# A change to a kernel

A Trainium2 kernel in raw Bass. Each change is traced through the code before it is run; then its result is given, and at the end why.

## The inputs

From the reference program:

~~~python
kernel_name = 'mk_prb_d1_jaxref_r4_de8ee5'
~~~

The reference program's inputs, by name, type and shape:

~~~text
L0_attn_X: float32 [8, 512, 256]
L0_attn_Wq: float32 [16, 256, 128]
L0_attn_bq: float32 [16, 128]
L0_attn_Wk: float32 [16, 256, 128]
L0_attn_bk: float32 [16, 128]
L0_attn_Wv: float32 [16, 256, 64]
L0_attn_bv: float32 [16, 64]
L0_attn_Wo: float32 [1024, 256]
L0_attn_bo: float32 [256]
L0_attn_gamma: float32 [256]
L0_attn_beta: float32 [256]
L0_attn_lam: float32 []
L0_ffn_switch_w: float32 [256, 8]
L0_ffn_switch_b: float32 [8]
L0_ffn_w1: float32 [8, 256, 1024]
L0_ffn_b1: float32 [8, 1024]
L0_ffn_w2: float32 [8, 1024, 256]
L0_ffn_b2: float32 [8, 256]
~~~

## The kernel

This version passes the check below. Parts that the changes do not touch are left out, as marked.

~~~python
from contextlib import ExitStack
import concourse.bass as bass
from concourse import mybir
F32 = mybir.dt.float32
F32R = mybir.dt.float32r
I32 = mybir.dt.int32
U32 = mybir.dt.uint32
ALU = mybir.AluOpType
ACT = mybir.ActivationFunctionType
AXX = mybir.AxisListType.X
P, LOG_P = 128, 7
B, S, E = 8, 512, 256
H, D = 16, 64
T = B * S
NT = T // P
KT = E // P
EPS = 1e-5
SCALE = float(D) ** -0.5
OUT_SCALE = 1.0 - 0.8
NE, F = 8, 1024
FT = F // P
FFN_TILE = 256
PAIR_TILES, HALF_TILES = T // FFN_TILE, NE - 1
FFN_TILES = PAIR_TILES + HALF_TILES
PAIR_SLOTS = PAIR_TILES * FFN_TILE
SLOTS = PAIR_SLOTS + HALF_TILES * P
FS = FFN_TILE // P
PAIRS = H // 2
QT = S // P
# ... lines 30 to 43 left out
MOMENT_STEPS, RECIPROCAL_STEP = 9, 5
def moments_first(nc, step, stats, mom):
    v = nc.vector
    mean, dif, ve, rec = (mom[:, k, :] for k in (0, 2, 3, 4))
    v.tensor_tensor(mean, stats[:, :, 1], stats[:, :, 4], ALU.add)
    v.tensor_tensor(dif, stats[:, :, 1], stats[:, :, 4], ALU.subtract)
    step(v.tensor_tensor(ve, stats[:, :, 2], stats[:, :, 5], ALU.add))
    v.tensor_scalar(mean, mean, 0.5, None, ALU.mult)
    v.tensor_scalar(dif, dif, 0.5, None, ALU.mult)
    step(v.tensor_scalar(ve, ve, 1.0 / E, EPS, ALU.mult, ALU.add))
    step(v.tensor_tensor(dif, dif, dif, ALU.mult))
    step(v.tensor_tensor(ve, ve, dif, ALU.add))
    step(v.reciprocal(rec, ve))
def moments_second(nc, dve, step, mom, s_root, roots):
    v = nc.vector
    rstd, dif, ve, root = (mom[:, k, :] for k in (1, 2, 3, 5))
    dve.wait_ge(s_root, roots)
    step(v.tensor_tensor(dif, root, root, ALU.mult))
    step(v.tensor_tensor(dif, dif, ve, ALU.mult))
    step(v.tensor_scalar(dif, dif, -0.5, 1.5, ALU.mult, ALU.add))
    step(v.tensor_tensor(rstd, root, dif, ALU.mult))
GROUP = 2 * P
GROUPS = T // GROUP
TURNS = ((0, 2), (2, 9), (9, 16))
# ... lines 68 to 75 left out
def front_stage(nc, ins, wp_d, xn_d, oW_d, oP_d, consts, slot_u, prob, tile_expert, token, ahead, s_ost):
    with ExitStack() as ctx:
        def sb(name, shape, dt=F32):
            return ctx.enter_context(nc.sbuf_tensor(name, shape, dt))
        def ps(name, shape):
            return ctx.enter_context(nc.psum_tensor(name, shape, F32))
        def sem(name):
            return ctx.enter_context(nc.semaphore(name))
# ... lines 84 to 121 left out
        moment_tiles, (ex,) = then([(f"stats{i}", [P, c, 6], F32) for i, c in enumerate(counts)]
                                + [(f"mom{i}", [P, 7, c], F32) for i, c in enumerate(counts)],
                                [("e", [P, EX, 2, S], F32)])
        stats, mom = moment_tiles[0:len(TURNS)], moment_tiles[len(TURNS):]
# ... lines 126 to 128 left out
        (xin,), pTs = then([("xin", [P, NT, E], F32)],
# ... lines 130 to 145 left out
        s_const, s_sw, s_bias = sem("n_const"), sem("n_sw"), sem("n_bias")
        s_x = [sem(f"n_x{n}") for n in range(GROUPS)]
        s_xst, s_stat, s_m, s_root, s_xn = sem("n_xst"), sem("n_stat"), sem("n_mom"), sem("n_root"), sem("n_xn")
        s_xnd = sem("n_xnd")
        s_xtr, s_xT, s_swhi, s_swlo = sem("n_xtr"), sem("n_xT"), sem("n_swhi"), sem("n_swlo")
        s_raw, s_rawv = [sem(f"w_raw{a}") for a in range(2)], [sem(f"w_rawv{a}") for a in range(2)]
        s_wvhi, s_wvlo = sem("w_vhi"), sem("w_vlo")
        s_wqs = sem("w_qs")
        s_wqhi, s_wqlo, s_wst = sem("w_qhi"), sem("w_qlo"), [sem(f"w_st{j}") for j in range(2)]
        s_ones, s_slots, s_hot, s_table, s_token, s_hot_dve = (sem(f"r_{x}") for x in ("ones", "slots", "hot", "table", "token", "hot_dve"))
        s_marks = sem("r_marks")
        s_lg, s_rd, s_re, s_rank, s_route = sem("r_lg"), sem("r_dve"), sem("r_exp"), sem("r_rank"), sem("r_route")
        s_w, s_wv = [sem(f"a_w{j}") for j in range(2)], [sem(f"a_wv{a}") for a in range(2)]
        s_dup = [[sem(f"a_dup{j}{u}") for u in range(2)] for j in range(2)]
        s_xhi, s_xlo = sem("a_xhi"), sem("a_xlo")
        s_proj, s_hi, s_lo, s_vp, s_v = sem("a_proj"), sem("a_hi"), sem("a_lo"), sem("a_vp"), sem("a_v")
        s_score, s_max, s_exp = sem("a_score"), sem("a_max"), sem("a_exp")
        s_rec, s_e2, s_comb = sem("a_rec"), sem("a_e2"), sem("a_comb")
        s_tr, s_pT, s_pv, s_ohi, s_o = sem("a_tr"), sem("a_pT"), sem("a_pv"), sem("a_ohi"), sem("a_o")
        s_lam, s_bq = sem("a_lam"), sem("a_bq")
# ... lines 166 to 190 left out
        def one_hot(engine, c, s_done):
            engine.tensor_scalar(low_hot_of(c), marks[:, 0:P], line[:, c:c + 1], None, ALU.is_equal)
            engine.tensor_scalar(high_hot[:, c, :], marks[:, M_HIGH:M_HIGH + SC], column[:, c:c + 1],
                                 consts[:, C_TOKEN + c:C_TOKEN + c + 1], ALU.is_equal, ALU.mult).then_inc(s_done, 1)
# ... lines 195 to 214 left out
        def normed(n):
            if n in ACT_GROUPS:
                return s_xn, 2 * ACT_GROUPS.index(n) + 2
            return s_xnd, 2 * DVE_GROUPS.index(n) + 2
# ... lines 219 to 223 left out
        def _(sp):
# ... lines 225 to 293 left out
            for n in range(9, GROUPS):
# ... lines 295 to 342 left out
        def _(pool):
            def split_x(quarter):
# ... lines 345 to 351 left out
                nc.gpsimd.tensor_tensor(xl[:, :, quarter * P:(quarter + 1) * P], x, hi.bitcast(F32), ALU.subtract
                                        ).then_inc(s_xlo, 1)
            def low_v(pair):
                pool.wait_ge(s_wvhi, pair + 1)
                nc.gpsimd.tensor_tensor(wv_of(pair, 1), wv_of(pair, 1, wv_raw), wv_of(pair, 0).bitcast(F32),
                                        ALU.subtract).then_inc(s_wvlo, 1)
            def store_xn(n):
                pool.wait_ge(*normed(n))
                pool.dma_start(xn_v[n], xin[:, 2 * n:2 * n + 2, :]).then_inc(s_xst, 16)
            def low_qk(pair, half):
                pool.wait_ge(s_wqhi, 2 * pair + half + 1)
                j, a, b = pair % 2, half * HALF, (half + 1) * HALF
                nc.gpsimd.tensor_tensor(w[j][:, 1, a:b], raw[j][:, a:b], w[j][:, 0, a:b].bitcast(F32),
                                        ALU.subtract).then_inc(s_wqlo, 1)
            for e in range(NE):
                last_op = nc.gpsimd.memset(weight[:, e:e + 1], float(NE - e))
            last_op.then_inc(s_ones, 1)
            low_qk(0, 0)
            pool.wait_ge(s_xhi, 1)
            nc.gpsimd.tensor_tensor(xl[:, :, 0:S], xT[:, :, 0:S], xh[0][:, :, :].bitcast(F32), ALU.subtract
# ... lines 372 to 375 left out
            nc.gpsimd.tensor_tensor(wv[0][:, 1, :, 2 * P:WVC], sw[:, :, :], wv[0][:, 0, :, 2 * P:WVC].bitcast(F32),
                                    ALU.subtract).then_inc(s_swlo, 1)
# ... lines 378 to 382 left out
            for n in range(7, GROUPS):
                store_xn(n)
            for g in range(STEPS):
# ... lines 386 to 391 left out
                nc.gpsimd.tensor_scalar(e2, e2, rrec[:, g % 4, 1:2], lam[:, 0:1], ALU.mult, ALU.mult).then_inc(s_e2, 1)
# ... lines 393 to 416 left out
            for s in range(FS):
                ahead.gather(pool, 1, s)
        @block.scalar
        def _(act):
# ... lines 421 to 435 left out
            def root(i):
                act.wait_ge(s_m, FIRST_SHIFT * i + RECIPROCAL_STEP)
                nc.scalar.activation(mom[i][:, 5, :], mom[i][:, 4, :], ACT.Sqrt).then_inc(s_root, 1)
            def normalise(n):
                i = turn_of(n)
                act.wait_ge(s_m, FIRST_SHIFT * (i + 1))
                for s in range(2):
                    c = 2 * (n - TURNS[i][0]) + s
                    tile = xin[:, 2 * n + s, :]
                    nc.scalar.activation(tile, tile, ACT.Identity, bias=mom[i][:, 6, c:c + 1],
                                         scale=mom[i][:, 1, c:c + 1]).then_inc(s_xn, 1)
# ... lines 447 to 460 left out
            def copy_pT(g):
                pair, st = g // TPP, g % TPP
                act.wait_ge(s_tr, g + 1)
                if g == 0:
                    act.wait_ge(s_xst, 16 * GROUPS)
# ... lines 466 to 477 left out
            root(0)
# ... lines 479 to 490 left out
            root(1)
# ... lines 492 to 503 left out
            root(2)
# ... lines 505 to 514 left out
            for n in range(11, GROUPS):
                evacuate(n)
            for g in range(STEPS):
# ... lines 518 to 525 left out
                for m in range(2):
# ... lines 527 to 533 left out
                    nc.scalar.activation(ex[:, g % EX, m, :], p_score[g % 2][:, m, :], ACT.Exp,
                                         bias=nmax[:, g % 2, m:m + 1],
                                         accum_out=rsum[:, g % 4, m:m + 1]).then_inc(s_exp, 1)
# ... lines 537 to 572 left out
        def _(dve):
            vec = nc.vector
            done = {i: 0 for i in range(len(TURNS))}
            def step_of(i):
                def step(ins_):
                    done[i] += 1
                    ins_.then_inc(s_m, 1)
                    dve.wait_ge(s_m, FIRST_SHIFT * i + done[i])
                return step
            def statistics(i):
                a, b = TURNS[i]
                for n in range(a, b):
                    dve.wait_ge(s_x[n], 16)
                    for s in range(2):
                        vec.bn_stats(stats[i][:, 2 * (n - a) + s, :], xin[:, 2 * n + s, :]).then_inc(s_stat, 1)
                dve.wait_ge(s_stat, 2 * b)
                moments_first(nc, step_of(i), stats[i], mom[i])
            def shift_and_scale(i):
                step = step_of(i)
                moments_second(nc, dve, step, mom[i], s_root, i + 1)
                step(vec.scalar_tensor_tensor(out=mom[i][:, 6, :], in0=mom[i][:, 0, :], scalar=-1.0,
                                              in1=mom[i][:, 1, :], op0=ALU.mult, op1=ALU.mult))
            def normalise(n):
                i = turn_of(n)
                for s in range(2):
                    c = 2 * (n - TURNS[i][0]) + s
                    tile = xin[:, 2 * n + s, :]
                    vec.tensor_scalar(tile, tile, mom[i][:, 0, c:c + 1], mom[i][:, 1, c:c + 1],
                                      ALU.subtract, ALU.mult).then_inc(s_xnd, 1)
            def routing():
                done = [0]
                def step(ins_):
                    done[0] += 1
                    ins_.then_inc(s_rd, 1)
                def ready():
                    dve.wait_ge(s_rd, done[0])
                dve.wait_ge(s_lg, NT)
                step(vec.tensor_reduce(col[:, :], lg[:, :, :], AXX, ALU.max))
                yield
                ready()
                step(vec.tensor_tensor(lg[:, :, :], lg[:, :, :], col[:, :].unsqueeze(2).to_broadcast(tne),
                                       ALU.subtract))
# ... lines 615 to 619 left out
                step(vec.tensor_reduce(den[:, :], exr[:, :, :], AXX, ALU.add))
                yield
                ready()
                step(vec.reciprocal(prob[:, :], den[:, :]))
                yield
                dve.wait_ge(s_ones, 2)
                step(vec.tensor_tensor(exr[:, :, :], oh[:, :, :], weight[:, :].unsqueeze(1).to_broadcast(tne),
                                       ALU.mult))
                yield
                ready()
                step(vec.tensor_reduce(col[:, :], exr[:, :, :], AXX, ALU.max))
                yield
                ready()
                step(vec.tensor_tensor(oh[:, :, :], exr[:, :, :], col[:, :].unsqueeze(2).to_broadcast(tne),
                                       ALU.is_equal))
                yield
                assert done[0] == ONEHOT
                dve.wait_ge(s_rank, 1)
                cnt = pC.rearrange("p t e -> p e t")
                for e in range(NE):
                    last_op = vec.tensor_tensor_scan(inc[:, e, :], ones[:, 0:NT], cnt[:, e, :], 0.0,
                                                     ALU.mult, ALU.add)
                step(last_op)
                yield
                ready()
                step(vec.tensor_tensor(exc[:, :, :], inc[:, :, :], cnt, ALU.subtract))
                yield
                ready()
                step(vec.tensor_tensor(lg[:, :, :], pR, exc[:, :, :].rearrange("p e t -> p t e"), ALU.add))
# ... lines 649 to 652 left out
                step(vec.tensor_tensor(units_of, count.to_broadcast(eu),
                                       marks[:, M_UNIT:M_PAIR].unsqueeze(1).to_broadcast(eu), ALU.is_gt))
                yield
                ready()
                step(vec.tensor_reduce(units[:, :], units_of, AXX, ALU.add))
                yield
                ready()
                step(vec.tensor_tensor(pairs_of, count.to_broadcast(ep),
# ... lines 661 to 663 left out
                step(vec.tensor_reduce(pairs[:, :], pairs_of, AXX, ALU.add))
                yield
                ready()
                step(vec.tensor_tensor_scan(pair_end[:, :], ones[:, 0:NE], pairs[:, :], 0.0, ALU.mult, ALU.add))
# ... lines 668 to 671 left out
                step(vec.tensor_tensor(pair_base[:, :], pair_end[:, :], pairs[:, :], ALU.subtract))
                yield
                ready()
                step(vec.scalar_tensor_tensor(out=less[:, :], in0=pair_base[:, :], scalar=float(PAIR_TILES),
                                              in1=pair_stop[:, :], op0=ALU.min, op1=ALU.subtract))
                yield
                ready()
                step(vec.scalar_tensor_tensor(out=singles[:, :], in0=less[:, :], scalar=float(FS), in1=units[:, :],
                                              op0=ALU.mult, op1=ALU.add))
# ... lines 681 to 685 left out
                step(vec.tensor_tensor_scan(single_end[:, :], ones[:, 0:NE], singles[:, :], 0.0, ALU.mult, ALU.add))
                yield
                step(vec.tensor_scalar(limit[:, :], less[:, :], -float(FFN_TILE), None, ALU.mult))
                yield
                ready()
                step(vec.tensor_tensor(single_at[:, :], single_end[:, :], singles[:, :], ALU.subtract))
                yield
                ready()
                step(vec.tensor_scalar(single_at[:, :], single_at[:, :], float(P), float(PAIR_SLOTS), ALU.mult, ALU.add))
                yield
                ready()
                step(vec.tensor_tensor(single_at[:, :], single_at[:, :], limit[:, :], ALU.subtract))
                yield
                ready()
                step(vec.scalar_tensor_tensor(out=shift[:, :], in0=pair_base[:, :], scalar=float(FFN_TILE),
                                              in1=single_at[:, :], op0=ALU.mult, op1=ALU.subtract))
                yield
                ready()
                step(vec.tensor_tensor(exr[:, :, :], lg[:, :, :], limit[:, :].unsqueeze(1).to_broadcast(tne), ALU.is_lt))
                yield
                ready()
                step(vec.tensor_tensor(exr[:, :, :], exr[:, :, :], shift[:, :].unsqueeze(1).to_broadcast(tne), ALU.mult))
                yield
                step(vec.tensor_tensor(lg[:, :, :], lg[:, :, :], single_at[:, :].unsqueeze(1).to_broadcast(tne), ALU.add))
                yield
                ready()
                step(vec.tensor_tensor(lg[:, :, :], lg[:, :, :], exr[:, :, :], ALU.add))
                yield
                ready()
                step(vec.tensor_tensor(lg[:, :, :], lg[:, :, :], oh[:, :, :], ALU.mult))
                yield
                ready()
                step(vec.tensor_reduce(col[:, :], lg[:, :, :], AXX, ALU.add))
# ... lines 719 to 729 left out
                vec.scalar_tensor_tensor(out=line[:, :], in0=column[:, :], scalar=-float(P), in1=col[:, :],
                                         op0=ALU.mult, op1=ALU.add).then_inc(s_slots, 1)
                yield
                for ends, a, b in ((pair_end, 0, PAIR_TILES), (single_end, PAIR_TILES, FFN_TILES)):
                    fe = [P, b - a, NE]
                    step(vec.tensor_tensor(past[:, a:b, :], ends[:, :].unsqueeze(1).to_broadcast(fe),
                                           consts[:, C_T + a:C_T + b].unsqueeze(2).to_broadcast(fe), ALU.is_le))
                    yield
                ready()
                step(vec.tensor_reduce(te_f[:, :], past, AXX, ALU.add))
# ... lines 740 to 746 left out
            def low_part(pair, what):
# ... lines 748 to 751 left out
                vec.scalar_tensor_tensor(out=parts[what[0]][u][:, 1, :], in0=bank_of(pair, what)[:, :], scalar=b,
                                         in1=parts[what[0]][u][:, 0, :].bitcast(F32),
                                         op0=ALU.add, op1=ALU.subtract).then_inc(s_lo, 1)
            def add_bv(n):
# ... lines 756 to 759 left out
                rows = bv[:, 2 * P * (it % QT):2 * P * (it % QT + 1)]
                banks = v_banks(n)
                if not with_logits(n):
                    vec.tensor_tensor(v[it % 2][:, 2 * half:2 * half + 2, :],
                                      banks[0][0].rearrange("p (t d) -> p t d", d=2 * P),
                                      rows.unsqueeze(1).to_broadcast([P, 2, 2 * P]), ALU.add).then_inc(s_v, 1)
                    return
                for s, (bank, o) in enumerate(banks):
                    t = n // PAIRS * QT + 2 * half + s
                    vec.tensor_tensor(lg[:, t, :], bank[:, 2 * P:WVC], swb[:, :], ALU.add).then_inc(s_lg, 1)
                    last_op = vec.tensor_tensor(v[it % 2][:, 2 * half + s, :], bank[:, 0:2 * P], rows, ALU.add)
                last_op.then_inc(s_v, 1)
            def reciprocals(g):
                dve.wait_ge(s_exp, 2 * g + 2)
                vec.reciprocal(rrec[:, g % 4, :], rsum[:, g % 4, :]).then_inc(s_rec, 1)
            def combine(g):
# ... lines 776 to 779 left out
                vec.scalar_tensor_tensor(out=pm[:, g % 4, :], in0=ex[:, g % EX, 0, :], scalar=rrec[:, g % 4, 0:1],
                                         in1=ex[:, g % EX, 1, :], op0=ALU.mult, op1=ALU.add).then_inc(s_comb, 1)
            def low_o(pair):
                dve.wait_ge(s_ohi, parted(pair))
                vec.tensor_tensor(oT[:, 1, :], p_pv[:, :], oT[:, 0, :].bitcast(F32), ALU.subtract
                                  ).then_inc(s_o, 1)
# ... lines 786 to 792 left out
            vec.tensor_scalar(bias[:, :, 0:2], bias[:, :, 0:2], SCALE, None, ALU.mult).then_inc(s_bq, 1)
            vec.tensor_scalar(lam[:, :], lam[:, :], -1.0, None, ALU.mult).then_inc(s_lam, 1)
# ... lines 795 to 800 left out
            for n in range(9, GROUPS):
# ... lines 802 to 805 left out
            for g in range(STEPS):
# ... lines 807 to 810 left out
                vec.tensor_reduce(nmax[:, g % 2, :], p_score[g % 2][:, :, :], AXX, ALU.max,
# ... lines 812 to 821 left out
                if st == 2 and pair >= 2 and not whole(pair - 2):
                    low_o(pair - 2)
# ... lines 824 to 835 left out
            assert next(route_on, "over") == "over"
# ... lines 837 to 840 left out
            def w1_low(n):
                for k in range(KT):
                    dve.wait_ge(ahead.s_w1hi, KT * n + k + 1)
                    w1p = ahead.tiles["w1p"][n]
                    vec.tensor_tensor(w1p[:, 1, k, :], ahead.tiles["w1"][n][:, k, :], w1p[:, 0, k, :].bitcast(F32),
                                      ALU.subtract).then_inc(ahead.s_w1lo, 1)
            w1_low(0)
            low_o(NPAIRS - 2)
            dve.wait_ge(ahead.s_xhi, 1)
            vec.tensor_tensor(ahead.xsp[0][:, 1, :, :], ahead.p_x[0][:, :, :], ahead.xsp[0][:, 0, :, :].bitcast(F32),
                              ALU.subtract).then_inc(ahead.s_xlo, 1)
            w1_low(1)
        @block.tensor
        def _(pe):
            def transpose_x(n):
                pe.wait_ge(*normed(n))
                if n >= 4:
                    pe.wait_ge(s_xT, n - 3)
                for k in range(KT):
                    for s in range(2):
                        last_op = nc.tensor.transpose(pX[n % 4][:, k, s * P:(s + 1) * P],
                                                      xin[:, 2 * n + s, k * P:(k + 1) * P], ident)
                last_op.then_inc(s_xtr, 1)
# ... lines 864 to 869 left out
            def project(pair, what):
# ... lines 871 to 894 left out
                for k in range(KT):
                    for c, (a, b) in enumerate(((0, 0), (0, 1), (1, 0))):
                        last_op = nc.tensor.matmul(bank[:, :], weights(j, a, what[0], u, k), x_part(batch, b, k, 0, S),
                                                   start=(k == 0 and c == 0), stop=(k == KT - 1 and c == 2))
                last_op.then_inc(s_proj, 1)
            def values(n):
# ... lines 901 to 913 left out
                for s, (bank, o) in enumerate(v_banks(n)):
                    c = (2 * half + s) * P
                    for k in range(KT):
                        for i, (a, b) in enumerate(((0, 0), (0, 1), (1, 0))):
                            last_op = nc.tensor.matmul(bank[:, o:o + columns], x_part(batch, a, k, c, c + P),
                                                       wv[it % 2][:, b, k, 0:columns],
                                                       start=(k == 0 and i == 0), stop=(k == KT - 1 and i == 2))
                last_op.then_inc(s_vp, 1)
            def scores(g):
# ... lines 923 to 928 left out
                for m in range(2):
                    for part in range(2):
                        last_op = nc.tensor.matmul(p_score[g % 2][:, m, :],
                                                   qs[j][u][:, m, qt * P:(qt + 1) * P], ks[j][u][:, m, part, :],
                                                   start=(part == 0), stop=(part == 1))
                last_op.then_inc(s_score, 1)
            def transposes(g):
# ... lines 936 to 940 left out
                for k in range(QT):
                    last_op = nc.tensor.transpose(p_tr[:, k, :], pm[:, g % 4, k * P:(k + 1) * P], ident)
                last_op.then_inc(s_tr, 1)
            def times_v(pair, key_tiles):
# ... lines 945 to 952 left out
                for k in key_tiles:
                    for u in range(2):
                        c = j * P + u * D
                        last_op = nc.tensor.matmul(p_pv[u * D:(u + 1) * D, :], v[it % 2][:, k, c:c + D],
                                                   pT[j][u][:, k, :], start=(k == 0), stop=(k == QT - 1))
                if key_tiles[-1] == QT - 1:
                    last_op.then_inc(ahead.s_last_pv if pair == NPAIRS - 1 else s_pv, 1)
            def find_tokens(quarter):
# ... lines 961 to 965 left out
                for c in range(NT // 4 * quarter, NT // 4 * (quarter + 1)):
                    last_op = nc.tensor.matmul(p_token, low_hot_of(c), high_hot[:, c, :],
                                               start=(c == 0), stop=(c == NT - 1))
                if quarter == 3:
                    last_op.then_inc(s_table, 1)
            def first_transposes():
                pe.wait_ge(s_token, 1)
                pe.wait_ge(ahead.landed["xs"][0], 16 * FS)
                for k in range(KT):
                    for s in range(FS):
                        last_op = nc.tensor.transpose(ahead.p_x[0][:, k, s * P:(s + 1) * P],
                                                      ahead.tiles["xs"][0][s][:, k * P:(k + 1) * P], ident)
                last_op.then_inc(ahead.s_tr, 1)
# ... lines 979 to 989 left out
            for n in range(11, GROUPS):
                transpose_x(n)
            pe.wait_ge(s_xT, GROUPS)
# ... lines 993 to 1019 left out
class Ahead:
    def __init__(self, nc, ins, xn_d, tile_expert, token, oT, warm, sem):
        sems = {k: [sem(f"f_{k}{j}") for j in range(2)] for k in ("xs", "w1", "w2", "b1", "b2")}
        self.oT, self.warm = oT, warm
        self.s_tr, self.s_xhi, self.s_xlo = sem("f_tr"), sem("f_xhi"), sem("f_xlo")
        self.s_w1hi, self.s_w1lo = sem("f_w1hi"), sem("f_w1lo")
        self.s_last_pv, self.s_last_hi, self.s_last_lo = sem("a_last_pv"), sem("a_last_hi"), sem("a_last_lo")
        self.nc, self.ins, self.xn_d, self.tile_expert, self.token, self.landed = nc, ins, xn_d, tile_expert, token, sems
        self.rest = [P, FS * 2 * E + 2 * FT + 2 * E]
        self.p_last = None
        with ExitStack() as early:
            def two(name, shape, dt=F32):
                return [early.enter_context(nc.sbuf_tensor(f"{name}_{j}", shape, dt)) for j in range(2)]
            self.tiles = {"w1p": two("w1p", [P, 2, KT, F], F32R), "w1": two("w1", [P, KT, F]),
                          "w2": two("w2", [P, FT, E])}
            self.tiles["xs"] = [two(f"xs{j}", [P, E]) for j in range(FS)]
            self.tiles["b1"], self.tiles["b2"] = two("b1", [P, FT]), two("b2", [P, E])
            two("w2p_place", [P, 2, FT, E])
            self.xsp = two("xsp", [P, 2, KT, FFN_TILE], F32R)
        with ExitStack() as early:
            for bank in range(6):
                early.enter_context(nc.psum_tensor(f"bank{bank}", [P, S], F32))
            self.p_x = [early.enter_context(nc.psum_tensor(f"p_x{j}", [P, KT, FFN_TILE], F32)) for j in range(2)]
# ... lines 1043 to 1050 left out
    def gather(self, pool, n, s):
        c = n * FS + s if n < PAIR_TILES else PAIR_TILES * (FS - 1) + n
        pool.indirect_dma_start(
            out=self.tiles["xs"][n % 2][s][:, :], out_offset=None, in_=self.xn_d,
            in_offset=bass.IndirectOffsetOnAxis(ap=self.token[:, c:c + 1], axis=0)
        ).then_inc(self.landed["xs"][n % 2], 16)
def ffn_and_output_stage(nc, ins, ys_d, oW_d, oP_d, consts, tile_expert, slot_u, prob, ahead, s_oT, out):
    with ExitStack() as ctx:
        def sb(name, shape, dt=F32):
            return ctx.enter_context(nc.sbuf_tensor(name, shape, dt))
        def ps(name, shape):
            return ctx.enter_context(nc.psum_tensor(name, shape, F32))
        def sem(name):
# ... lines 1064 to 1069 stand in the diff
            with ExitStack() as early:
                was = [early.enter_context(nc.sbuf_tensor(*x)) for x in first]
            return was, [ctx.enter_context(nc.sbuf_tensor(*x)) for x in second]
        w1p, w1, w2, b1, b2, xs = (ahead.tiles[k] for k in ("w1p", "w1", "w2", "b1", "b2", "xs"))
        sb("w1p_home", [P, 2, KT, F])
        op0 = sb("op0", o_shape, F32R)
        of = [sb(f"of{c}", [P, WHOLE, G]) for c in range(2)]
        sb("of_home", [P, 2 * (KT * F - WHOLE * G)])
        op1 = sb("op1", o_shape, F32R)
        sb("loads_home", ahead.rest)
        w2p = [sb(f"w2p_{j}", [P, 2, FT, E], F32R) for j in range(2)]
        xsp, p_x = ahead.xsp, ahead.p_x
        sb("xsp_home", [P, 2, 2, KT, FFN_TILE])
        (h,), acc = then([("h", [P, HG, 2, FFN_TILE], F32)], [(f"acc{r}", [P, 2, E], F32) for r in range(R)])
        hp0 = sb("hp0", [P, 2, FT, FFN_TILE], F32R)
        (hp1,), (op2,) = then([("hp1", [P, 2, FT, FFN_TILE], F32R)], [("op2", o_shape, F32R)])
        hp, op = [hp0, hp1], [op0, op1, op2]
        y = [sb(f"y{j}", [P, FS, E]) for j in range(2)]
        wo, wop = sb("wo", [P, PAIRS, E]), sb("wop", [P, 2, PAIRS, E], F32R)
        BO_LOW = 32
        rows, bo_rows, bop = sb("rows", [P, 3, E]), sb("bo_rows", [P, E]), sb("bop", [P, E], F32R)
        ones, ones_r = sb("out_ones", [P, P]), sb("ones_r", [P, P], F32R)
# ... lines 1092 to 1099 stand in the diff
        p_o = p_x + [ps(f"p_o{a}", [P, 2, E]) for a in range(2)]
        ps("p_x_home", [P, 2 * S])
        def sems(name):
            return [sem(f"{name}{j}") for j in range(2)]
        s_xs, s_w1, s_w2, s_b1, s_b2 = (ahead.landed[k] for k in ("xs", "w1", "w2", "b1", "b2"))
# ... lines 1105 to 1114 stand in the diff
        s_hhi, s_hlo = sem("f_hhi"), sem("f_hlo")
        s_w2hi, s_w2lo, s_w2lo_dve = sem("f_w2hi"), sem("f_w2lo"), sem("f_w2lo_dve")
        ident = consts[:, C_ID:C_ID + P]
        ys_v = ys_d[0:PAIR_SLOTS, :].rearrange("(n s p) e -> n p s e", s=FS, p=P)
        THREE = ((0, 0), (0, 1), (1, 0))
        X_AT, HALF_F = 1, FT // 2
        LOOPED = FFN_TILES - 1
        LOOP_END = PAIR_TILES // 2 - 2
        assert LOOPED % 2 == 0 and PAIR_TILES % 2 == 0
        def op_free(engine, n):
# ... lines 1125 to 1131 left out
            else:
                engine.wait_ge(s_oy, n - OPS + 1)
        class Turn:
            def __init__(self, n, j, half, exact):
# ... lines 1136 to 1138 left out
                self.fs, self.fs_next, self.fs_before = (width(n + d) if exact else FS for d in (0, 1, -1))
# ... lines 1140 to 1163 left out
        def _(sp):
# ... lines 1165 to 1186 left out
            def store(n, j, fs):
                sp.wait_ge(s_yb, n + 1)
                if fs == 1:
                    a = PAIR_SLOTS + (n - PAIR_TILES) * P
                    sp.dma_start(ys_d[a:a + P, :], y[j][:, 0, :]).then_inc(s_st[j], 16)
                else:
                    sp.dma_start(ys_v[bass.ds(n, 1)].rearrange("a p s e -> (a p) s e"), y[j][:, :, :]
                                 ).then_inc(s_st[j], 16)
# ... lines 1195 to 1198 left out
            def load_x(n):
                if n >= R:
                    sp.wait_ge(s_out, 2 * (n - R) + 2)
                sp.dma_start(x[n % R][:, :, :], x_v[n]).then_inc(s_x[n % R], 16)
# ... lines 1203 to 1207 left out
            def load_parts(n):
                op_free(sp, n)
                for c in range(2):
                    sp.dma_start(op[n % OPS][:, c, WHOLE:PAIRS, :].bitcast(F32), oP_v[:, c, :, n * G:(n + 1) * G]
                                 ).then_inc(s_op[n % OPS], 16)
            def first_of_output():
                sp.dma_start(wo[:, :, :], ins["wo"]).then_inc(s_wo, 16)
                sp.dma_start(rows[:, :, :], ins["out_rows"]).then_inc(s_rows_in, 16)
                sp.wait_ge(s_oT, 16 * B * PAIRS)
                for n in range(R):
# ... lines 1218 to 1228 left out
            def store_out(n):
                sp.wait_ge(s_out, 2 * n + 2)
                sp.dma_start(out_v[n], acc[n % R][:, :, :]).then_inc(s_ost[n % R], 16)
            for n in range(GROUPS):
                if n + OPS < GROUPS:
                    load_whole(n + OPS)
                    load_parts(n + OPS)
                if n >= 2:
                    store_out(n - 2)
                    if n - 2 + R < GROUPS:
                        load_x(n - 2 + R)
            store_out(GROUPS - 2)
            store_out(GROUPS - 1)
            for r in range(R):
                sp.wait_ge(s_ost[r], 16 * (GROUPS // R))
            sp.wait_ge(s_st[0], 16 * (LOOPED // 2 + 1))
            sp.wait_ge(s_st[1], 16 * (LOOPED // 2))
        @block.gpsimd
        def _(pool):
# ... lines 1248 to 1253 left out
            for n in range(FFN_TILES):
# ... lines 1255 to 1260 left out
                nc.gpsimd.tensor_tensor(w2p[j][:, 1, 0:f, :], w2[j][:, 0:f, :], w2p[j][:, 0, 0:f, :].bitcast(F32),
                                        ALU.subtract).then_inc(s_w2lo, 1)
            def add_beta(n):
                pool.wait_ge(s_x[n % R], 16 * (n // R + 1))
                nc.gpsimd.tensor_tensor(x[n % R][:, :, :], x[n % R][:, :, :],
                                        beta.unsqueeze(1).to_broadcast([P, 2, E]), ALU.add).then_inc(s_xb, 1)
            def fetch(n):
                r = n % R
                if n >= R:
                    pool.wait_ge(s_base, 2 * (n - R) + 2)
# ... lines 1271 to 1277 left out
            for n in range(R):
                add_beta(n)
            pool.wait_ge(s_st[0], 16 * (LOOPED // 2 + 1))
            pool.wait_ge(s_st[1], 16 * (LOOPED // 2))
            for n in range(GROUPS):
                fetch(n)
                if n >= R:
                    add_beta(n)
        @block.scalar
        def _(act):
# ... lines 1288 to 1292 left out
            def body(t):
# ... lines 1294 to 1297 left out
                for g in range(HG):
# ... lines 1299 to 1307 left out
                    if g == X_AT and t.first():
                        x_high(1, 1, True, FS)
                if t.has(1) and not t.first():
                    x_high(n + 1, 1 - j, not t.after(1), t.fs_next)
                if not t.first():
                    act.wait_ge(s_w2[j], 16 * (t.half + 1))
                    nc.scalar.copy(w2p[j][:, 0, :, :], w2[j][:, :, :]).then_inc(s_w2hi, 1)
                if t.exact and n == 1:
                    act.wait_ge(ahead.s_last_pv, 1)
# ... lines 1317 to 1325 stand in the diff
                act.wait_ge(s_bo, 2)
                nc.scalar.copy(bop[:, :], bo_rows[:, :]).then_inc(s_wohi, 1)
            def high_o(n):
                act.wait_ge(s_of[n % 2], 16 * (n // 2 + 1))
                op_free(act, n)
                nc.scalar.copy(op[n % OPS][:, 0, 0:WHOLE, :], of[n % 2][:, :, :]).then_inc(s_ohi, 1)
            turns(body, after_third=output_weights)(act)
# ... lines 1333 to 1344 stand in the diff
            def x_low(n, j, fs):
                dve.wait_ge(s_xhi, n + 1)
                v.tensor_tensor(xsp[j][:, 1, :, 0:fs * P], p_x[j][:, :, 0:fs * P],
                                xsp[j][:, 0, :, 0:fs * P].bitcast(F32), ALU.subtract).then_inc(s_xlo, 1)
            def w1_high(n, j, half, k, fresh):
                if k == 0:
                    dve.wait_ge(s_w1[j], 16 * (half + 1))
                    if not fresh:
                        dve.wait_ge(s_h, HG * (n - 1))
                v.tensor_copy(w1p[j][:, 0, k, :], w1[j][:, k, :]).then_inc(s_w1hi, 1)
            def w1_low(n, j, k):
                dve.wait_ge(s_w1hi, KT * n + k + 1)
                v.tensor_tensor(w1p[j][:, 1, k, :], w1[j][:, k, :], w1p[j][:, 0, k, :].bitcast(F32),
                                ALU.subtract).then_inc(s_w1lo, 1)
            def add_b2(n, j, half, fresh, fs):
                dve.wait_ge(s_y, n + 1)
                dve.wait_ge(s_b2[j], 16 * (half + 1))
                if not fresh:
                    dve.wait_ge(s_st[j], 16 * half)
                v.tensor_tensor(y[j][:, 0:fs, :], p_y[j][:, 0:fs, :],
                                b2[j][:, :].unsqueeze(1).to_broadcast([P, fs, E]), ALU.add).then_inc(s_yb, 1)
            def body(t):
                n, j = t.n, t.j
                if t.first():
# ... lines 1369 to 1371 left out
                    v.tensor_tensor(w2p[0][:, 1, :, :], w2[0][:, :, :], w2p[0][:, 0, :, :].bitcast(F32), ALU.subtract
# ... lines 1373 to 1378 left out
                for g in range(HG):
# ... lines 1380 to 1382 left out
                    v.tensor_tensor(hp[j][:, 1, 2 * g:2 * g + 2, 0:t.fs * P], h[:, g, :, 0:t.fs * P],
                                    hp[j][:, 0, 2 * g:2 * g + 2, 0:t.fs * P].bitcast(F32), ALU.subtract
                                    ).then_inc(s_hlo, 1)
                    if g == X_AT and t.first():
                        x_low(1, 1, FS)
# ... lines 1388 to 1393 left out
                    x_low(n + 1, 1 - j, t.fs_next)
                if t.exact and n == 1:
                    dve.wait_ge(ahead.s_last_hi, 1)
                    v.tensor_tensor(ahead.oT[:, 1, :], ahead.p_last[:, :], ahead.oT[:, 0, :].bitcast(F32), ALU.subtract
                                    ).then_inc(ahead.s_last_lo, 1)
                if t.after(1):
                    add_b2(n - 1, 1 - j, t.half_before, not t.after(3), t.fs_before)
            assert HG == 2 * KT
# ... lines 1402 to 1408 stand in the diff
                                bop[BO_LOW:BO_LOW + 1, :].bitcast(F32), ALU.subtract).then_inc(s_bo, 1)
                v.tensor_tensor(wop[:, 1, :, :], wo[:, :, :], wop[:, 0, :, :].bitcast(F32), ALU.subtract
                                ).then_inc(s_wolo, 1)
            def low_o(n):
                dve.wait_ge(s_ohi, n + 1)
                v.tensor_tensor(op[n % OPS][:, 1, 0:WHOLE, :], of[n % 2][:, :, :],
                                op[n % OPS][:, 0, 0:WHOLE, :].bitcast(F32), ALU.subtract).then_inc(s_olo, 1)
            turns(body, after_third=output_weights)(dve)
            dve.wait_ge(s_w2hi, FFN_TILES)
            v.tensor_tensor(w2p[0][:, 1, HALF_F:FT, :], w2[0][:, HALF_F:FT, :], w2p[0][:, 0, HALF_F:FT, :].bitcast(F32),
                            ALU.subtract).then_inc(s_w2lo_dve, 1)
            for n in range(OPS):
                low_o(n)
            add_b2(FFN_TILES - 1, 0, LOOPED // 2, False, 1)
            def base(n):
                r = n % R
                dve.wait_ge(s_ff[r], 32 * (n // R + 1))
                dve.wait_ge(s_xb, n + 1)
                for s in range(2):
# ... lines 1428 to 1476 stand in the diff
                pe.wait_ge(s_xs[j], 16 * FS * (half + 1) if fs == FS else 16 * (PAIR_TILES // 2 * (FS - 1) + half + 1))
                if not fresh:
                    pe.wait_ge(s_xlo, n - 1)
                for k in range(KT):
                    for s in range(fs):
                        last_op = nc.tensor.transpose(p_x[j][:, k, s * P:(s + 1) * P],
                                                      xs[j][s][:, k * P:(k + 1) * P], ident)
                last_op.then_inc(s_tr, 1)
            def hidden(t):
# ... lines 1486 to 1488 left out
                for g in range(HG):
                    if t.after(1) or g >= 2:
                        pe.wait_ge(s_gelu, (n * HG + g - 1) * 2)
                    for f in range(2 * g, 2 * g + 2):
                        for k in range(KT):
                            for c, (a, b) in enumerate(THREE):
                                last_op = nc.tensor.matmul(
# ... lines 1496 to 1498 left out
                    last_op.then_inc(s_h, 1)
                    if g == X_AT and t.first():
                        transposes(1, 1, 0, True, FS)
            def outputs(n, j, fresh, fs):
# ... lines 1503 to 1506 left out
                for s in range(fs):
                    for f in range(FT):
                        for c, (a, b) in enumerate(THREE):
                            last_op = nc.tensor.matmul(
                                p_y[j][:, s, :], hp[j][:, a, f, s * P:(s + 1) * P], w2p[j][:, b, f, :],
                                start=(f == 0 and c == 0), stop=(f == FT - 1 and c == 2))
                last_op.then_inc(s_y, 1)
# ... lines 1514 to 1518 left out
                    outputs(t.n - 1, 1 - t.j, not t.after(3), t.fs_before)
            turns(body)(pe)
            pe.wait_ge(s_w2lo_dve, 1)
            outputs(FFN_TILES - 1, 0, False, 1)
            pe.wait_ge(s_wohi, 4)
            pe.wait_ge(s_wolo, 1)
            for n in range(GROUPS):
                c, r = n % OPS, n % R
# ... lines 1527 to 1533 stand in the diff
                        for i, (e, f) in enumerate(THREE):
                            last_op = nc.tensor.matmul(
                                p_o[r][:, s, :], op[c][:, e, k, s * P:(s + 1) * P], wop[:, f, k, :],
                                start=False, stop=(k == PAIRS - 1 and i == 2))
                last_op.then_inc(s_oy, 1)
def build(nc, ins, out):
    wp_d = nc.dram_tensor("weight_parts_scratch", [PAIRS, P, 2, WPAIR], F32).ap()
    xn_d = nc.dram_tensor("xn_scratch", [T, E], F32).ap()
    ys_d = nc.dram_tensor("ys_scratch", [SLOTS, E], F32).ap()
    oW_d = nc.dram_tensor("oT_whole_scratch", [WHOLE, P, T], F32).ap()
    oP_d = nc.dram_tensor("oT_parts_scratch", [PAIRS - WHOLE, P, 2, T], F32).ap()
    with ExitStack() as ctx:
        def sb(name, shape, dt=F32):
            return ctx.enter_context(nc.sbuf_tensor(name, shape, dt))
# ... lines 1548 to 1553 left out
        ahead = Ahead(nc, ins, xn_d, tile_expert, token, oT, warm, lambda name: ctx.enter_context(nc.semaphore(name)))
        front_stage(nc, ins, wp_d, xn_d, oW_d, oP_d, consts, slot_u, prob, tile_expert, token, ahead, s_oT)
        ffn_and_output_stage(nc, ins, ys_d, oW_d, oP_d, consts, tile_expert, slot_u, prob, ahead, s_oT, out)
def kernel(L0_attn_X, L0_attn_Wq, L0_attn_bq, L0_attn_Wk, L0_attn_bk, L0_attn_Wv, L0_attn_bv, L0_attn_Wo,
# ... lines 1558 to 1577 left out
    arrays = {
        "x": a(L0_attn_X).reshape(T, E),
# ... lines 1580 to 1590 left out
        "w2": a(L0_ffn_w2).reshape(NE, FT, P, E).transpose(0, 2, 1, 3),
        "b1": a(L0_ffn_b1).reshape(NE, FT, P).transpose(0, 2, 1),
        "b2": np.broadcast_to(a(L0_ffn_b2)[:, None, :], (NE, P, E)),
        "wo": a(L0_attn_Wo).reshape(PAIRS, P, E).transpose(1, 0, 2),
# ... lines 1595 to 1599 left out
    out = nc.dram_tensor("out", [T, E], F32, kind="ExternalOutput").ap()
    build(nc, ins, out)
    r = run_bass_kernel_spmd(nc, [{"in_" + k: x for k, x in arrays.items()}], core_ids=[0])
    return r.results[0]["out"].reshape(B, S, E)
~~~

## The check

Each version is built for the chip and then run in the instruction-level simulator with its race detector on. The run must end, and the outputs must be finite and agree with the reference within bounds. A version can fail by a data race, a semaphore race, a deadlock, NaN or inf, wrong values, a read of memory that it has not written, or a refusal by the build. The simulator fills memory that was never written with NaN and refuses most reads of bytes that still belong to an earlier tile.

## Change 1, to the kernel above

~~~diff
--- before.py
+++ after.py
@@ -1064,6 +1064,8 @@
             return ctx.enter_context(nc.semaphore(name))
         HG = FT // 2
         G, R, GROUPS = 2 * P, 4, T // (2 * P)
+        OUT_TURNS = [(n, n + 1) for n in range(0, GROUPS - 2, 2)] + [(GROUPS - 2,), (GROUPS - 1,)]
+        STEPS_OF_TURN = 6
         OPS = 3
         o_shape = [P, 2, PAIRS, G]
         def then(first, second):
@@ -1092,8 +1094,9 @@
         gamma, beta = rows[:, 1, :], rows[:, 2, :]
         x = [sb(f"x{r}", [P, 2, E]) for r in range(R)]
         ff = [[sb(f"ff{r}{s}", [P, E]) for s in range(2)] for r in range(R)]
-        ostats = [sb(f"ostats{a}", [P, 4, 6]) for a in range(2)]
+        squares = [y[1][:, s, :] for s in range(FS)]
         mom = [sb(f"omom{a}", [P, 6, 4]) for a in range(2)]
+        wo_mean, bo_mean = sb("wo_mean", [P, PAIRS]), sb("bo_mean", [P, 1])
         warm = ahead.warm
         p_h = [ps(f"p_h{a}", [P, 2, FFN_TILE]) for a in range(2)]
         p_y = [ps(f"p_y{j}", [P, FS, E]) for j in range(2)]
@@ -1105,10 +1108,11 @@
         s_st = sems("f_st")
         s_wo, s_rows_in, s_ones, s_scaled = sem("o_wo"), sem("o_rows"), sem("o_ones"), sem("o_scaled")
         s_wohi, s_wolo, s_bo = sem("o_wohi"), sem("o_wolo"), sem("o_bo")
+        s_mean, s_centred = sem("o_mean"), sem("o_centred")
         s_op, s_of = [sem(f"o_op{c}") for c in range(OPS)], [sem(f"o_of{c}") for c in range(2)]
         s_ohi, s_olo = sem("o_hi"), sem("o_lo")
         s_x, s_ff, s_ost = ([sem(f"o_{w}{r}") for r in range(R)] for w in ("x", "ff", "st"))
-        s_oy, s_bn, s_d, s_root = sem("o_y"), sem("o_bn"), sem("o_d"), sem("o_root")
+        s_oy, s_sq, s_d, s_root = sem("o_y"), sem("o_sq"), sem("o_d"), sem("o_root")
         s_xb, s_base, s_t, s_out = sem("o_xb"), sem("o_base"), sem("o_t"), sem("o_out")
         s_h, s_gelu, s_y, s_yb = sem("f_h"), sem("f_gelu"), sem("f_y"), sem("f_yb")
         s_tr, s_xhi, s_xlo, s_w1hi, s_w1lo = ahead.s_tr, ahead.s_xhi, ahead.s_xlo, ahead.s_w1hi, ahead.s_w1lo
@@ -1317,9 +1321,8 @@
                     act.wait_ge(s_oT, 16 * (B * PAIRS - 1))
                     nc.scalar.copy(ahead.oT[:, 0, :], ahead.p_last[:, :]).then_inc(ahead.s_last_hi, 1)
             def output_weights():
-                act.wait_ge(s_wo, 16)
+                act.wait_ge(s_centred, 2)
                 nc.scalar.copy(wop[:, 0, :, :], wo[:, :, :]).then_inc(s_wohi, 1)
-                act.wait_ge(s_rows_in, 16)
                 nc.scalar.copy(bop[:, :], rows[:, 0, :]).then_inc(s_wohi, 1)
                 act.wait_ge(s_ones, 1)
                 nc.scalar.copy(ones_r[:, :], ones[:, :]).then_inc(s_wohi, 1)
@@ -1333,12 +1336,25 @@
             for n in range(OPS):
                 high_o(n)
             nc.scalar.activation(warm[:, :], consts[:, 0:4], ACT.Sqrt)
-            for q in range(GROUPS // 2):
-                for n in (2 * q + OPS, 2 * q + OPS + 1):
-                    if n < GROUPS:
-                        high_o(n)
-                act.wait_ge(s_d, MOMENT_STEPS * q + RECIPROCAL_STEP)
-                nc.scalar.activation(mom[q % 2][:, 5, :], mom[q % 2][:, 4, :], ACT.Sqrt).then_inc(s_root, 1)
+            def square(n, i, k):
+                act.wait_ge(s_oy, n + 1)
+                if n == 0:
+                    act.wait_ge(s_st[1], 16 * (LOOPED // 2))
+                for s in range(2):
+                    if n >= 1:
+                        act.wait_ge(s_sq, 2 * n + s - 1)
+                    nc.scalar.activation(squares[s], p_o[n % R][:, s, :], ACT.Square,
+                                         accum_out=mom[i % 2][:, 0, 2 * k + s:2 * k + s + 1]).then_inc(s_sq, 1)
+            def root(i, c):
+                act.wait_ge(s_d, STEPS_OF_TURN * i + 2)
+                nc.scalar.activation(mom[i % 2][:, 3, 0:c], mom[i % 2][:, 2, 0:c], ACT.Sqrt).then_inc(s_root, 1)
+            for i, groups in enumerate(OUT_TURNS):
+                for k, n in enumerate(groups):
+                    square(n, i, k)
+                    if n == groups[-1]:
+                        root(i, 2 * len(groups))
+                    if n + OPS < GROUPS:
+                        high_o(n + OPS)
         @block.vector
         def _(dve):
             v = nc.vector
@@ -1402,7 +1418,19 @@
             def output_weights():
                 dve.wait_ge(s_rows_in, 16)
                 v.tensor_scalar(rows[:, 1:3, :], rows[:, 1:3, :], OUT_SCALE, None, ALU.mult).then_inc(s_scaled, 1)
+                dve.wait_ge(s_wo, 16)
+                v.tensor_reduce(wo_mean[:, :], wo[:, :, :], AXX, ALU.add).then_inc(s_mean, 1)
+                v.tensor_reduce(bo_mean[:, :], rows[:, 0, :], AXX, ALU.add).then_inc(s_mean, 1)
+                dve.wait_ge(s_mean, 2)
+                v.tensor_scalar(wo_mean[:, :], wo_mean[:, :], 1.0 / E, None, ALU.mult).then_inc(s_mean, 1)
+                v.tensor_scalar(bo_mean[:, :], bo_mean[:, :], 1.0 / E, None, ALU.mult).then_inc(s_mean, 1)
+                dve.wait_ge(s_mean, 4)
+                v.tensor_tensor(wo[:, :, :], wo[:, :, :], wo_mean[:, :].unsqueeze(2).to_broadcast([P, PAIRS, E]),
+                                ALU.subtract).then_inc(s_centred, 1)
+                v.tensor_scalar(rows[:, 0, :], rows[:, 0, :], bo_mean[:, 0:1], None, ALU.subtract
+                                ).then_inc(s_centred, 1)
                 dve.wait_ge(s_wohi, 2)
+                dve.wait_ge(s_centred, 2)
                 dve.wait_ge(s_ones, 2)
                 v.tensor_copy(bo_rows[0:1, :], bop[0:1, :].bitcast(F32)).then_inc(s_bo, 1)
                 v.tensor_tensor(bo_rows[BO_LOW:BO_LOW + 1, :], rows[BO_LOW:BO_LOW + 1, 0, :],
@@ -1428,49 +1456,53 @@
                     v.scalar_tensor_tensor(out=x[r][:, s, :], in0=ff[r][s][:, :],
                                            scalar=prob[:, 2 * n + s:2 * n + s + 1], in1=x[r][:, s, :],
                                            op0=ALU.mult, op1=ALU.add).then_inc(s_base, 1)
-            def normed(n):
-                r, m = n % R, mom[n // 2 % 2]
+            def times_gamma(n):
+                r = n % R
+                dve.wait_ge(s_sq, 2 * n + 2)
                 if n >= R:
                     dve.wait_ge(s_ost[r], 16 * (n // R))
-                for s in range(2):
-                    k = 2 * (n % 2) + s
-                    v.scalar_tensor_tensor(out=acc[r][:, s, :], in0=p_o[r][:, s, :], scalar=m[:, 0, k:k + 1],
-                                           in1=gamma, op0=ALU.subtract, op1=ALU.mult).then_inc(s_t, 1)
-            def result(n):
-                r, m = n % R, mom[n // 2 % 2]
-                dve.wait_ge(s_t, 2 * n + 2)
+                v.tensor_tensor(acc[r][:, :, :], p_o[r][:, :, :], gamma.unsqueeze(1).to_broadcast([P, 2, E]), ALU.mult
+                                ).then_inc(s_t, 1)
+            def result(n, m, k):
+                r = n % R
+                dve.wait_ge(s_t, n + 1)
                 dve.wait_ge(s_base, 2 * n + 2)
                 for s in range(2):
-                    k = 2 * (n % 2) + s
-                    v.scalar_tensor_tensor(out=acc[r][:, s, :], in0=acc[r][:, s, :], scalar=m[:, 1, k:k + 1],
+                    v.scalar_tensor_tensor(out=acc[r][:, s, :], in0=acc[r][:, s, :],
+                                           scalar=m[:, 5, 2 * k + s:2 * k + s + 1],
                                            in1=x[r][:, s, :], op0=ALU.mult, op1=ALU.add).then_inc(s_out, 1)
-            for q in range(GROUPS // 2):
-                a = q % 2
+            for i, groups in enumerate(OUT_TURNS):
+                m = mom[i % 2]
+                total, ve, rec, near, dif, rstd = (m[:, row, 0:2 * len(groups)] for row in range(6))
                 done = [0]
                 def step(ins_):
                     done[0] += 1
                     ins_.then_inc(s_d, 1)
-                    dve.wait_ge(s_d, MOMENT_STEPS * q + done[0])
-                    if done[0] == RECIPROCAL_STEP:
-                        if 2 * q + OPS < GROUPS:
-                            low_o(2 * q + OPS)
-                        base(2 * q)
-                        base(2 * q + 1)
-                for c in range(2):
-                    n = 2 * q + c
-                    dve.wait_ge(s_oy, n + 1)
-                    for s in range(2):
-                        last_op = v.bn_stats(ostats[a][:, 2 * c + s, :], p_o[n % R][:, s, :])
-                    last_op.then_inc(s_bn, 1)
-                dve.wait_ge(s_bn, 2 * q + 2)
-                moments_first(nc, step, ostats[a], mom[a])
-                moments_second(nc, dve, step, mom[a], s_root, q + 1)
-                for c in range(2):
-                    normed(2 * q + c)
-                if 2 * q + OPS + 1 < GROUPS:
-                    low_o(2 * q + OPS + 1)
-                for c in range(2):
-                    result(2 * q + c)
+                    dve.wait_ge(s_d, STEPS_OF_TURN * i + done[0])
+                last = groups[-1]
+                for n in groups[:-1]:
+                    times_gamma(n)
+                    if n > 0:
+                        base(n)
+                    if n + OPS < GROUPS:
+                        low_o(n + OPS)
+                dve.wait_ge(s_sq, 2 * last + 2)
+                step(v.tensor_scalar(ve, total, 1.0 / E, EPS, ALU.mult, ALU.add))
+                step(v.reciprocal(rec, ve))
+                times_gamma(last)
+                if i == 0:
+                    base(0)
+                base(last)
+                if last + OPS < GROUPS:
+                    low_o(last + OPS)
+                dve.wait_ge(s_root, i + 1)
+                step(v.tensor_tensor(dif, near, near, ALU.mult))
+                step(v.tensor_tensor(dif, dif, ve, ALU.mult))
+                step(v.tensor_scalar(dif, dif, -0.5, 1.5, ALU.mult, ALU.add))
+                step(v.tensor_tensor(rstd, near, dif, ALU.mult))
+                assert done[0] == STEPS_OF_TURN
+                for k, n in enumerate(groups):
+                    result(n, m, k)
         @block.tensor
         def _(pe):
             def transposes(n, j, half, fresh, fs):
@@ -1527,7 +1559,7 @@
                 pe.wait_ge(s_op[c], 32 * (n // OPS + 1))
                 pe.wait_ge(s_olo, n + 1)
                 if n >= R:
-                    pe.wait_ge(s_t, 2 * (n - R) + 2)
+                    pe.wait_ge(s_t, n - R + 1)
                 for s in range(2):
                     nc.tensor.matmul(p_o[r][:, s, :], ones_r[:, :], bop[:, :], start=True, stop=False)
                     for k in range(PAIRS):
~~~

### Trace

1. The diff in order.
   - New `OUT_TURNS`, `STEPS_OF_TURN = 6`.
   - `ostats` goes. `squares` aliases `y[1]`. New `wo_mean` [P,8] and `bo_mean` [P,1].
   - New `s_mean`, `s_centred`; `s_bn` becomes `s_sq`.
   - ACT `output_weights` waits on `s_centred` instead of `s_wo` and `s_rows_in`.
   - ACT's output loop gains `square` (p_o to y[1], accumulator to mom row 0) and a new `root`.
   - DVE `output_weights` centres `wo` and row 0 of `rows`.
   - DVE's output loop is rewritten: `times_gamma`, `result`, six steps.
   - PE waits for `s_t` at `n - R + 1`.

2. Turns: T = 4096, so GROUPS = 16. `range(0, 14, 2)` gives (0,1) to (12,13), then (14,) and (15,), nine turns. Each group appears once, in order.

3. Arithmetic. The old code took bn_stats of `p_o` alone. The projection is o·Wo + bo, whose mean over E is o·mean(Wo) + mean(bo). `wo_mean` reduces each [pair, E] row along E and is scaled by 1/256, likewise `bo_mean`. With both subtracted, the row mean of `p_o` is zero up to rounding. Then total/E + EPS is the biased variance plus epsilon. The refinement near·(1.5 − 0.5·near²·ve) is the old one. `acc = p_o·gamma`, then ·rstd + x, equals the old formula.

4. Do the centred weights reach all users? DVE waits for `s_rows_in` 16 and `s_wo` 16, reduces (s_mean 2), waits, scales (4), waits, subtracts with `s_centred` reaching 2. ACT waits for 2 before copying `wop` and `bop`, so the two removed DMA waits are carried by DVE's waits. DVE itself waits for `s_centred` 2 before the low parts. `s_wohi` still totals 4 for PE. Both high and low parts are of centred data.

5. Could the new ACT wait on DVE close a cycle? Both run `output_weights` after the third turn. ACT already waited there for `s_bo` 2 from DVE, and DVE for `s_wohi` 2 from ACT. The centring on DVE needs only two DMAs, both already needed at this point. No new cycle shows.

6. `squares` on `y[1]`: the stores read it. FFN_TILES = 16 + 7 = 23, LOOPED = 22; odd tiles 1 to 21 are 11 stores, 176. `square(0)` waits for `s_st[1]` 16·11 = 176, the full total. The last tile, 22, uses y[0]. Each store waited for `s_yb`, so DVE's writes are ordered too.

7. Rewrites of `squares`: at n = 1, s = 0 the wait is 1, the completion of (0,0); s = 1 waits for 2, that of (0,1). At n = 15 the waits are 29 and 30, exactly the previous writers. Same-engine overwrites are thus waited for.

8. mom reuse. ACT's square in turn i writes row 0 of mom[i%2]. The last reader is DVE's first step in turn i−2, s_d = 6(i−2)+1. ACT has already passed `root(i-1)`, which waited for 6(i−1)+2, larger. Row 3, read by steps 3 and 6 of turn i−2, is covered by the same wait. Columns: turns of two groups use 0 to 3, of one group 0 to 1, within [P,6,4]; rows are 0 to 5.

9. DVE's overwrites of rows 1, 2, 4, 5 in turn i: ACT's reading of row 2 in turn i−2 is closed by `s_root` ≥ i−1. `result` of turn i−2 reads row 5 on DVE itself; many waited steps lie between it and the rewrite. `total` is read after `s_sq` ≥ 2·last+2, and the increment sits on the accumulating activation, the form used for `rsum`.

10. PSUM: each `p_o` is 2·256·4 = 2048 bytes, one bank. The Trainium skill's PSUM page says any two engines on one bank × quadrant collide, reads included. ACT reads after `s_oy` n+1; DVE reads after `s_sq` 2n+2, when both ACT reads are finished. PE returns for group n+4 at s_t ≥ n+1, the single increment of `times_gamma(n)`. At n = 4 the threshold is 1, at n = 15 it is 12. No pair overlaps. Only one input of `times_gamma` is PSUM.

11. gamma is now read by `times_gamma(0)` before `base(0)`, whose `s_xb` used to order it after the scaling. Does anything still order it? The scaling is followed on DVE by reductions whose `s_mean` DVE waits for. `moments_first` relies on the same thing: two unincremented operations covered by a wait on the third's increment. VectorE is a strict FIFO per the Trainium skill's PSUM page, and here whole instructions with a waited completion stand between. The read is ordered.

12. acc: `times_gamma(n)` for n ≥ 4 waits for `s_ost[r]` 16·(n//4), every earlier store of the slot. `result` waits for `s_t` n+1 and `s_base` 2n+2. Base order is 0,1 in turn 0 (`if n > 0` skips, then `i == 0`), then 2,3, up to 14, 15: ascending, as the counts require.

13. Deadlock, turn 0. ACT: square(0), high_o(3), square(1), root(0), high_o(4). DVE: times_gamma(0), low_o(3) needing s_ohi 4 (already given before square(1)), two steps (s_d 2), times_gamma(1), base(0), base(1), low_o(4) needing s_ohi 5, given after root(0), which needs only s_d 2. It proceeds.

14. Middle, turn 2 (4,5): PE group 5 needs low_o(5), done in turn 1 at n = 2, and s_t 2. high_o(8) needs SP's trip 5, preceded by store_out(2), whose result belongs to turn 1. load_x(5) is in trip 3, behind store_out(1), turn 0. Pool's fetch(4) needs s_base 2, turn 0. Last: turn 6 issues low_o(15) at n = 12; turns 7 and 8 issue none. The wait inside `load_whole` is left out; a natural reuse wait on low_o(n−2) is met by these orders.

15. Space falls: 192 bytes of `ostats` go against 36 new ones. Two more semaphores are created. Square is filler in the table sets of the engine, and ACT reading PSUM into SBUF is legal.

16. No fault found. The riskiest new access is ACT's scratch write over `y[1]`, closed by `act.wait_ge(s_st[1], 16 * (LOOPED // 2))`; next comes the p_o hand-over from ACT to DVE, closed by `dve.wait_ge(s_sq, 2 * n + 2)`. The forecast is a pass, with remaining doubt in the left-out load waits.

Verdict before the run: it passes the check (chance of passing: 88 in 100).

### Result

The version passed the check. It also gave the right result on a Trainium2 chip.

## Why change 1 passed

A near version failed with a data race:

~~~text
PsumBankConflict: PSUM bank conflict (core 0): Activation READ(p_x0) and the earlier DVE READ(p_x0) both use PSUM bank 6, partitions 0-31, and nothing orders them: the earlier instruction is DVE instruction #2347 and engine Activation is only synchronized with DVE instructions through #2343.
Prior Instruction I-24808 : DVE TensorTensor wait:S[o_y]>=1 out=[dt.float32@acc0_set:[[512, 128], [1, 512]]] in=[dt.float32@p_x0_set:[[512, 128], [1, 512]], dt.float32@rows_set+256:[[768, 128], [0, 2], [1, 256]]] op=AluOpType.mult  update:S[o_t]++1
[cut]
~~~

From that version to this one:

~~~diff
--- before.py
+++ after.py
@@ -1459,5 +1459,5 @@
             def times_gamma(n):
                 r = n % R
-                dve.wait_ge(s_oy, n + 1)
+                dve.wait_ge(s_sq, 2 * n + 2)
                 if n >= R:
                     dve.wait_ge(s_ost[r], 16 * (n // R))
@@ -1480,18 +1480,20 @@
                     ins_.then_inc(s_d, 1)
                     dve.wait_ge(s_d, STEPS_OF_TURN * i + done[0])
-                for n in groups:
+                last = groups[-1]
+                for n in groups[:-1]:
                     times_gamma(n)
-                    if n != groups[-1] and n + OPS < GROUPS:
-                        if n >= 2:
-                            base(n)
+                    if n > 0:
+                        base(n)
+                    if n + OPS < GROUPS:
                         low_o(n + OPS)
-                dve.wait_ge(s_sq, 2 * groups[-1] + 2)
+                dve.wait_ge(s_sq, 2 * last + 2)
                 step(v.tensor_scalar(ve, total, 1.0 / E, EPS, ALU.mult, ALU.add))
                 step(v.reciprocal(rec, ve))
-                for n in groups:
-                    if not (n >= 2 and n != groups[-1] and n + OPS < GROUPS):
-                        base(n)
-                if groups[-1] + OPS < GROUPS:
-                    low_o(groups[-1] + OPS)
+                times_gamma(last)
+                if i == 0:
+                    base(0)
+                base(last)
+                if last + OPS < GROUPS:
+                    low_o(last + OPS)
                 dve.wait_ge(s_root, i + 1)
                 step(v.tensor_tensor(dif, near, near, ALU.mult))
@@ -1559,5 +1561,4 @@
                 if n >= R:
                     pe.wait_ge(s_t, n - R + 1)
-                    pe.wait_ge(s_sq, 2 * (n - R) + 2)
                 for s in range(2):
                     nc.tensor.matmul(p_o[r][:, s, :], ones_r[:, :], bop[:, :], start=True, stop=False)
~~~

The riskiest place is the shared read of `p_o`. ACT's `square(n)` reads it with `ACT.Square`, and DVE's `times_gamma(n)` reads the same bank. Both need only PE's `s_oy` to have data.

The rule comes from the Trainium skill's PSUM page and the message agrees: two engines on one bank and 32-partition quadrant conflict even when both only read. `dve.wait_ge(s_sq, 2 * n + 2)` keeps them apart, because both squares of group n have completed before DVE starts.

The near version had `dve.wait_ge(s_oy, n + 1)` there. Its message shows this: the DVE TensorTensor with `wait:S[o_y]>=1`, `op=AluOpType.mult` and `update:S[o_t]++1` is `times_gamma(0)`, reading `p_x0`, which is `p_o[0]`. The Activation READ of `p_x0` is likely the square of group 0, though the printed part does not name that instruction. The DVE read waited on PE's `s_oy`, and `square(0)` waits on PE's `s_oy` and the stores' `s_st[1]`; neither waited for the other's read, so nothing ordered them.

The new wait also makes PE's dropped `pe.wait_ge(s_sq, 2 * (n - R) + 2)` unnecessary, since `s_t` at n - R + 1 now implies both squares are done. The skill page measured such read pairs as errors on trn2. The near version on a chip: not run.

The trace in hindsight. The forecast was right, and step 10 decided it: it cited reads colliding with reads, and closed the pair with `s_sq` 2n+2, the very line the near version lacked. Step 15's "Square is filler in the table sets" is a guess: the skill names relu, copy, identity and abs as fillers, and lists square only among the activation functions and the precision budgets. Step 14 leaned on "a natural reuse wait" in the left-out `load_whole`; the pass shows that the output loop does not deadlock. Step 11's remark on what `s_xb` used to order also rests on left-out Pool lines, but its closure by DVE's own `s_mean` waits is printed.

To carry over. When a change gives a second engine a read of a PSUM bank and 32-partition quadrant that another engine also reads, check that one reader waits for the other's completion; both waiting for the matmul is not enough.
